# A change to a kernel

A Trainium2 kernel in raw Bass. Each change is traced through the code before it is run; then its result is given, and at the end why.

## The inputs

From the reference program:

~~~python
kernel_name = 'mk_conv_seq_d2_conv_nchw384_r2_5b8438'
~~~

The reference program's inputs, by name, type and shape:

~~~text
x: float32 [16, 192, 56, 56]
L0_conv_pw_w: float32 [192, 192]
L0_conv_pw_g: float32 [192]
L0_conv_pw_b: float32 [192]
L0_conv_pw_m: float32 [192]
L0_conv_pw_v: float32 [192]
L0_conv_dwk_w: float32 [192, 1, 13, 13]
L0_conv_dwk_g: float32 [192]
L0_conv_dwk_b: float32 [192]
L0_conv_dwk_m: float32 [192]
L0_conv_dwk_v: float32 [192]
L0_conv_dw1_w: float32 [192]
L0_conv_dw1_g: float32 [192]
L0_conv_dw1_b: float32 [192]
L0_conv_dw1_m: float32 [192]
L0_conv_dw1_v: float32 [192]
L1_conv_ln1_g: float32 [192]
L1_conv_ln1_b: float32 [192]
L1_conv_ln2_g: float32 [192]
L1_conv_ln2_b: float32 [192]
L1_conv_gamma1: float32 [192]
L1_conv_gamma2: float32 [192]
L1_conv_att_alpha: float32 [4]
L1_conv_att_w1: float32 [192, 1, 1, 1]
L1_conv_att_w3: float32 [192, 1, 3, 3]
L1_conv_att_w5: float32 [192, 1, 5, 5]
L1_conv_att_wk: float32 [192, 192]
L1_conv_att_wv: float32 [192, 192]
L1_conv_att_wr: float32 [192, 192]
L1_conv_att_wo: float32 [192, 192]
L1_conv_sp_decay: float32 [2, 192]
L1_conv_sp_first: float32 [2, 192]
L1_conv_ffn_alpha: float32 [4]
L1_conv_ffn_w1: float32 [192, 1, 1, 1]
L1_conv_ffn_w3: float32 [192, 1, 3, 3]
L1_conv_ffn_w5: float32 [192, 1, 5, 5]
L1_conv_ffn_wk: float32 [768, 192]
L1_conv_ffn_wv: float32 [192, 768]
L1_conv_ffn_wr: float32 [192, 192]
~~~

## The kernel

This version passes the check below. Parts that the changes do not touch are left out, as marked.

~~~python
from contextlib import ExitStack
import concourse.bass as bass
from concourse import mybir
F32 = mybir.dt.float32
F32R = mybir.dt.float32r
ALU = mybir.AluOpType
ACT = mybir.ActivationFunctionType
AX_X = mybir.AxisListType.X
C = 192
W = 56
HW = W * W
CT = 96
KT = C // CT
HID = 4 * C
HT = HID // 128
G = 8
NG = C // G
PJ = W // 2
K13, K5, K3 = 13, 5, 3
PITCH = 62
PXC = 2 * W
PXP = PITCH + W
JC = 4
NCH = PJ // JC
TC = JC * PXC
NQ = NCH
UNITS = 2 * NQ
ROWS_AT = [3, 5, 6, 8, 9, 11, 12]
RESIDUAL_AT = [5, 7, 8, 10, 11, 12, 13]
RING = 4
QT = HW // NQ
QW = W // NQ
LN_EPS = 1e-5
BN_EPS = 1e-5
NEG = -1e30
VEC = ["pw_v", "dwk_v", "dw1_v", "pw_g", "dwk_g", "dw1_g", "pw_b", "dwk_b", "dw1_b",
       "pw_m", "dwk_m", "dw1_m", "dw1_w", "ln1_g", "ln1_b", "ln2_g", "ln2_b", "gamma1", "gamma2",
       "dec0", "dec1", "first0", "first1"]
NV = len(VEC)
V = {n: i for i, n in enumerate(VEC)}
def band(k):
    dmax = (k // 2 + 1) // 2
    centre = 2 * PITCH * dmax + PXP - 1
    return dmax, centre, 2 * centre + 2, 2 * PITCH * 2 * dmax + PXP
def free(ap, pattern, offset=0):
    return bass.AP(ap.tensor, ap.offset + offset, [list(ap.ap[0])] + pattern)
def dram(t, offset, pattern):
    return bass.AP(t.tensor, offset, pattern)
def taps_view(ap, k, centre):
    return free(ap, [[PITCH, k], [1, k]], centre - (k // 2) * (PITCH + 1))
def rounded(ap):
    return ap.bitcast(F32R)
def split_matmul(pe, bank, w, x, start, stop):
    (w_hi, w_lo), (x_hi, x_lo) = ([rounded(p) for p in t] for t in (w, x))
    pe.matmul(bank, w_hi, x_hi, start=start, stop=False)
    pe.matmul(bank, w_hi, x_lo, start=False, stop=False)
    return pe.matmul(bank, w_lo, x_hi, start=False, stop=stop)
class Mem:
    def __init__(self, nc, ctx):
        self.nc, self.ctx = nc, ctx
    def sb(self, name, shape, dt=F32):
        return self.ctx.enter_context(self.nc.sbuf_tensor(name, shape, dt))
    def ps(self, name, shape=(128, 512)):
        return self.ctx.enter_context(self.nc.psum_tensor(name, list(shape), F32))
    def sem(self, name):
        return self.ctx.enter_context(self.nc.semaphore(name))
def pair_batch(t, B, b, offset=None):
    row = B * G * PJ
    return dram(t, b * G * PJ if offset is None else offset, [[row, PXC], [PXC * row, NG], [1, G * PJ]])
def pair_group(t, B, g):
    row = B * G * PJ
    return dram(t, g * PXC * row, [[row, PXC], [1, row]])
def copy_pairs(eng, to, of, signal):
    for r in range(2):
        tile, rest = slice(r * PITCH, r * PITCH + W), r * W
        part = []
        for ap in (to, of):
            dims = [list(d) for d in ap.ap]
            if dims[0][1] == PXP:
                part.append(ap[tile])
            else:
                part.append(bass.AP(ap.tensor, ap.offset + rest * dims[0][0], [[dims[0][0], W]] + dims[1:]))
        eng.dma_start(part[0], part[1]).then_inc(signal, 16)
def by_group(t):
    return t[:, :, :].rearrange("p (g c) j -> p g (c j)", g=NG)
def prepare(nc, ins, keep, wpw, shift_pw, f13_d, f5a_d, f5f_d, sa_d, sf_d, bias_d):
    with ExitStack() as ctx:
# ... lines 88 to 114 left out
        step = m.sem("prep_steps")
# ... lines 116 to 145 left out
        def _(dve):
            done = [0]
            def link(ins_):
                done[0] += 1
                ins_.then_inc(step, 1)
                dve.wait_ge(step, done[0])
# ... lines 152 to 157 left out
            dve.scalar_tensor_tensor(uw[:, :, :], rates[:, :, 2:4], 1.0 / HW,
                                     keep.decay[:, :, :], ALU.mult, ALU.add).then_inc(var_ready, 1)
            dve.wait_ge(root, 2)
            link(dve.reciprocal(sd[:, :, :], sd[:, :, :]))
# ... lines 162 to 210 left out
        def _(act):
# ... lines 212 to 214 left out
            act.wait_ge(var_ready, 3)
            act.activation(keep.bonus[:, :, :], uw[:, :, :], ACT.Exp).then_inc(expo, 1)
            act.wait_ge(step, folds[0])
            act.dma_start(f13_d.rearrange("(k p) n -> p k n", p=CT), f13[:, :, :]).then_inc(stored, 16)
# ... lines 219 to 224 left out
def pointwise(nc, B, x, wpw, shift_pw, xpw_d):
    with ExitStack() as ctx:
# ... lines 227 to 229 left out
        NB = 7
# ... lines 231 to 235 left out
        PAIRS = PJ // 2
        block = ctx.enter_context(nc.Block())
        def load(sp, b, u):
            sp.dma_start(xin[u][:, :, :], dram(x, b * C * HW, [[HW, CT], [CT * HW, KT], [1, HW]])
                         ).then_inc(loaded[u], 16)
        @block.sync
        def _(sp):
            load(sp, 0, 0)
            load(sp, 1, 1)
            with sp.Fori(0, B // 2 - 1) as i:
                for u in range(2):
                    sp.wait_ge(ps_ready, (i * 2 + u + 1) * PAIRS)
                    load(sp, i * 2 + (u + 2), u)
# ... lines 249 to 264 left out
        def _(dve):
            dve.sem_inc(ps_free, NB)
            with dve.Fori(0, B // 2) as i:
                for u in range(2):
                    dve.wait_ge(stored[u], i * 16 + 16)
                    for jp in range(PAIRS):
                        dve.wait_ge(ps_ready, i * (2 * PAIRS) + (u * PAIRS + jp + 1))
                        dve.tensor_tensor(
                            xp[u][:, :, 2 * jp:2 * jp + 2],
                            ps[jp % NB][0:PXC, 0:2 * C].rearrange("p (q c) -> p c q", q=2),
                            free(shift_pw[0:PXC, :], [[1, C], [0, 2]]), ALU.add).then_inc(ps_free, 1)
        @block.scalar
        def _(act):
            for u in range(2):
                act.sem_inc(stored[u], 16)
            with act.Fori(0, B // 2) as i:
                for u in range(2):
                    act.wait_ge(ps_free, i * (2 * PAIRS) + ((u + 1) * PAIRS + NB))
                    act.dma_start(pair_batch(xpw_d, B, i * 2 + u),
                                  by_group(xp[u])
                                  ).then_inc(stored[u], 16)
            for u in range(2):
                act.wait_ge(stored[u], 16 * (B // 2 + 1))
def depthwise(nc, B, name, src, parts, k, f_d, dst, bias_d, stats, flipped=False):
    dmax, centre, length, cols = band(k)
    N = B * PJ
    assert N <= 512
    with ExitStack() as ctx:
# ... lines 293 to 298 left out
        SLOTS = 4
# ... lines 300 to 319 left out
        IN = 32
        BASE = 2 * G
        step_in = PITCH if parts == PXP else W
        def channel(i, n):
            group = n // G
            return group % 2, n % G, i * (2 * G) + (n + 1), i + (group // 2 + 1)
        def rest_of_band(eng, i, n):
            u, cc, _, _ = channel(i, n)
            p = [q[0:parts, :] for q in wp[n % SLOTS]]
            eng.wait_ge(rounded_done, i * (4 * G) + (2 * n + 1))
            eng.tensor_tensor(rounded(p[1]), wt[u][0:parts, cc, :], p[0], ALU.subtract).then_inc(band_split, 1)
        @block.sync
        def _(sp):
            def place(g):
                return [g * (PXC * B * G * PJ), g * G, g * (G * length)]
            def load_input(at, u):
                whole = raw[u][:, :, :, :].rearrange("p b c j -> p (b c j)")
                group = dram(src, at[0], [[B * G * PJ, PXC], [1, B * G * PJ]])
                if parts == PXC:
                    sp.dma_start(whole[0:PXC], group).then_inc(in_loaded[u], 16)
                else:
                    copy_pairs(sp, whole, group, in_loaded[u])
            def load_bias(at, u):
                sp.dma_start(col[u][:, 0, :], dram(bias_d, at[1], [[0, PXP], [1, G]])
                             ).then_inc(in_loaded[u], 16)
            def load_bands(at, u):
                for r in range(2):
                    sp.dma_start(wt[u][r * step_in:r * step_in + W, :, :],
                                 dram(f_d, at[2] + PITCH * r, [[1, W], [length, G], [1, cols]])
                                 ).then_inc(w_loaded[u], 16)
            sp.wait_ge(zeroed, 4 if parts == PXP else 2)
            for u in range(2):
                load_input(place(u), u)
# ... lines 353 to 383 left out
        def _(pool):
            with pool.Fori(0, NG // 2) as i:
                for n in range(2 * G):
                    u, cc, _, _ = channel(i, n)
                    rest_of_band(pool, i, n)
                    pool.wait_ge(rounded_done, i * (4 * G) + (2 * n + 2))
                    p = zp[n % SLOTS]
                    pool.tensor_tensor(rounded(p[1][0:parts]), by_pair(z[u][0:parts, :, cc, :]), p[0][0:parts],
                                       ALU.subtract).then_inc(in_split, 1)
        @block.vector
        def _(dve):
# ... lines 395 to 399 left out
            dve.memset(s1[:, :], 0.0).then_inc(summed, 1)
            dve.memset(s2[:, :], 0.0).then_inc(summed, 1)
            dve.sem_inc(out_read, 2)
            by_pixel = lambda t: t[:, :, :, :].rearrange("p b c j -> p b j c")
            with dve.Fori(0, NG // 2) as i:
                for u in range(2):
                    dve.wait_ge(ps_free, i * (2 * G) + (G * (u + 2)))
                    dve.wait_ge(summed, i * 4 + (2 * u + 2))
                    dve.tensor_reduce(part[0][:, :, :], by_pixel(out[u]), AX_X, ALU.add).then_inc(reduced, 1)
                    dve.wait_ge(reduced, i * 4 + (2 * u + 1))
                    dve.tensor_add(s1[:, :], s1[:, :], flat(part[0])).then_inc(summed, 1)
                    dve.tensor_mul(sq[:, :, :, :], out[u][:, :, :, :], out[u][:, :, :, :]).then_inc(out_read, 1)
                    dve.wait_ge(out_read, i * 2 + (u + 3))
                    dve.tensor_reduce(part[1][:, :, :], by_pixel(sq), AX_X, ALU.add).then_inc(reduced, 1)
                    dve.wait_ge(reduced, i * 4 + (2 * u + 2))
                    dve.tensor_add(s2[:, :], s2[:, :], flat(part[1])).then_inc(summed, 1)
        @block.scalar
        def _(act):
# ... lines 418 to 420 left out
            def round_parts(i, n):
                u, cc, number, loads = channel(i, n)
                act.wait_ge(conv_done, i * (2 * G) + (n + 1 + BASE - SLOTS))
                if cc == 0:
                    act.wait_ge(w_loaded[u], loads * 32)
                    act.wait_ge(in_loaded[u], loads * IN)
                act.activation(rounded(wp[n % SLOTS][0][0:parts, :]), wt[u][0:parts, cc, :], ACT.Copy
                               ).then_inc(rounded_done, 1)
                act.activation(rounded(zp[n % SLOTS][0][0:parts]), by_pair(z[u][0:parts, :, cc, :]), ACT.Copy
                               ).then_inc(rounded_done, 1)
            def groups(i, last):
                for n in range(2 * G):
                    u, cc, _, _ = channel(i, n)
                    if n + AHEAD < 2 * G or not last:
                        round_parts(i, n + AHEAD)
                    if cc == 0:
                        act.wait_ge(stored[u], i * 32 + 32)
                        act.wait_ge(out_read, i * 2 + (u + 1))
                    act.wait_ge(conv_done, i * (2 * G) + (BASE + n + 1))
                    o = out[u][:, :, cc, :]
                    p = ps[cc][0:PXP, 0:N].rearrange("p (j b) -> p b j", b=B)
                    act.activation(o, p, ACT.Gelu, bias=col[u][:, 0, cc:cc + 1]).then_inc(ps_free, 1)
                    if cc == G - 1:
                        act.wait_ge(ps_free, i * (2 * G) + (G * (u + 2)))
                        copy_pairs(act, pair_group(dst, B, i * 2 + u),
                                   out[u][:, :, :, :].rearrange("p b c j -> p (b c j)"), stored[u])
            AHEAD = 3
# ... lines 448 to 454 left out
def omni(nc, B, name, src, f_d, s_d, dst, rs, ms):
    dmax, _, length, cols = band(K5)
    N = B * PJ
    assert N <= 512
    with ExitStack() as ctx:
# ... lines 460 to 464 left out
        SLOTS = 4
        wp = [[m.sb(f"{name}_band{s}_part{n}", [PXP, cols]) for n in range(2)] for s in range(SLOTS)]
        zp = [[m.sb(f"{name}_in{s}_part{n}", [PXP, PJ, B]) for n in range(2)] for s in range(SLOTS)]
        NB = 4
# ... lines 469 to 485 left out
        H = G // 2
        BASE = 2 * G
        W_LOADS, IN_LOADS = 48, 32
        flat = lambda t: t[:, :, :].rearrange("p j b -> p (j b)")
        def channel(i, n):
            group = n // G
            return group % 2, n % G, i * (2 * G) + (n + 1), i + (group // 2 + 1)
        @block.sync
        def _(sp):
            def place(g):
                return [g * (PXC * B * G * PJ), g * (G * length), g * (G * cols)]
            def load_input(at, u):
                whole = raw[u][:, :, :, :].rearrange("p b c j -> p (b c j)")
                group = dram(src, at[0], [[B * G * PJ, PXC], [1, B * G * PJ]])
                copy_pairs(sp, whole, group, in_loaded[u])
            def load_bands(at, u):
                for r in range(2):
                    sp.dma_start(wt[u][r * PITCH:r * PITCH + W, :, :],
                                 dram(f_d, at[1] + PITCH * r, [[1, W], [length, G], [1, cols]])
                                 ).then_inc(w_loaded[u], 16)
                sp.dma_start(wt[u][W:W + 1, :, :], dram(s_d, at[2], [[G * cols, 1], [cols, G], [1, cols]])
                             ).then_inc(w_loaded[u], 16)
# ... lines 508 to 537 left out
        def _(pool):
            with pool.Fori(0, NG // 2) as i:
                for n in range(2 * G):
                    u, cc, number, _ = channel(i, n)
                    pool.wait_ge(in_high, number)
                    p = zp[n % SLOTS]
                    pool.tensor_tensor(rounded(p[1][:, :, :]), z[u][:, cc], p[0][:, :, :], ALU.subtract
                                       ).then_inc(in_split, 1)
# ... lines 546 to 555 left out
            def scale(i, g, half):
                u, _, number, loads = channel(i, g * G)
                part = slice(half * H, (half + 1) * H)
                if half == 0:
                    dve.wait_ge(in_loaded[u], loads * IN_LOADS)
                    dve.wait_ge(conv_done, number + (G - 1))
                dve.tensor_mul(by_image(z[u][:, part]), raw[u][:, :, part, :], free(rs_ps, [[PJ, B], [0, H], [1, PJ]])
                               ).then_inc(scaled, 1)
            def centre_(i, g, half):
                v = z[g % 2][:, half * H:(half + 1) * H].rearrange("p c j b -> p c (j b)")
                dve.wait_ge(scaled, i * 4 + (2 * g + half + 1))
                dve.tensor_sub(v, v, free(ms_ps, [[0, H], [1, N]])).then_inc(centred, 1)
            def rest_of_band(i, n):
                u, cc, number, _ = channel(i, n)
                p = wp[n % SLOTS]
                dve.wait_ge(band_high, number)
                dve.tensor_tensor(rounded(p[1][:, :]), wt[u][:, cc, :], p[0][:, :], ALU.subtract
                                  ).then_inc(band_split, 1)
            def groups(i, last):
                for n in range(2 * G):
                    cc = n % G
                    rest_of_band(i, n)
                    if cc >= H and (n // G == 0 or not last):
                        (scale, centre_)[(cc - H) // 2](i, n // G + 1, cc % 2)
# ... lines 580 to 586 left out
        def _(act):
# ... lines 588 to 590 left out
            def round_parts(i, n):
                u, cc, number, loads = channel(i, n)
                act.wait_ge(conv_done, i * (2 * G) + (n + 1 + BASE - SLOTS))
                if cc == 0:
                    act.wait_ge(w_loaded[u], loads * W_LOADS)
                act.activation(rounded(wp[n % SLOTS][0][:, :]), wt[u][:, cc, :], ACT.Copy).then_inc(band_high, 1)
                act.wait_ge(centred, i * 4 + (2 * (n // G) + cc // H + 1))
                act.activation(rounded(zp[n % SLOTS][0][:, :, :]), z[u][:, cc], ACT.Copy
                               ).then_inc(in_high, 1)
            def groups(i, last):
                for n in range(2 * G):
                    u, cc, _, _ = channel(i, n)
                    if n + AHEAD < 2 * G or not last:
                        round_parts(i, n + AHEAD)
                    if cc == 0:
                        act.wait_ge(stored[u], i * 32 + 32)
                    act.wait_ge(conv_done, i * (2 * G) + (BASE + n + 1))
                    act.activation(out[u][:, :, cc, :], ps[n % NB][0:PXP, 0:N].rearrange("p (j b) -> p b j", b=B),
                                   ACT.Copy).then_inc(ps_free, 1)
                    if cc == G - 1:
                        act.wait_ge(ps_free, i * (2 * G) + (G * (u + 1) + NB))
                        copy_pairs(act, pair_group(dst, B, i * 2 + u),
                                   out[u][:, :, :, :].rearrange("p b c j -> p (b c j)"), stored[u])
            AHEAD = 3
# ... lines 615 to 619 left out
            for u in range(2):
                act.wait_ge(stored[u], 32 * (NG // 2 + 1))
def norm_scales(nc, name, s1, s2, minus_one, s1_d=None, s2_d=None, kept_d=None):
    with ExitStack() as ctx:
        m = Mem(nc, ctx)
# ... lines 625 to 631 left out
        step = m.sem(f"{name}_steps")
# ... lines 633 to 635 left out
        def _(sp):
            if s1_d is not None:
                sp.wait_ge(cleared, 2)
                copy_pairs(sp, s1[:, :], s1_d, loaded)
                copy_pairs(sp, s2[:, :], s2_d, loaded)
            if kept_d is not None:
                copy_pairs(sp, kept_d, s1[:, :], kept)
            sp.wait_ge(step, 5)
            sp.dma_start(s1[W:W + 1, :], minus_one).then_inc(gap_set, 16)
            sp.wait_ge(gap_set, 16)
        @block.vector
        def _(dve):
            if s1_d is not None:
                dve.memset(s1[:, :], 0.0).then_inc(cleared, 1)
                dve.memset(s2[:, :], 0.0).then_inc(cleared, 1)
                dve.wait_ge(loaded, 64)
            dve.tensor_scalar_mul(mean[:, :], s1[:, :], 1.0 / C).then_inc(step, 1)
# ... lines 653 to 657 left out
            dve.wait_ge(step, 3)
            dve.tensor_scalar(s2[:, :], s2[:, :], 0.0, LN_EPS, ALU.max, ALU.add).then_inc(var_ready, 1)
            dve.wait_ge(root, 1)
            dve.reciprocal(s2[:, :], s2[:, :]).then_inc(step, 1)
            dve.wait_ge(step, 4)
            if kept_d is not None:
                dve.wait_ge(kept, 32)
            dve.tensor_mul(s1[:, :], mean[:, :], s2[:, :]).then_inc(step, 1)
        @block.scalar
        def _(act):
            act.wait_ge(var_ready, 1)
            act.activation(s2[:, :], s2[:, :], ACT.Sqrt).then_inc(root, 1)
def transposed(bank, reverse=False):
    s = -1 if reverse else 1
    return free(bank[0:CT, :], [[PXP, JC], [s * PITCH, 2], [s, W]], PXP - 1 if reverse else 0)
def turned(bank, rows):
    return free(bank[0:rows, :], [[PXC, JC], [-1, PXC]], PXC - 1)
def by_pixel(ap):
    return ap.rearrange("p (j r w) -> p j r w", j=JC, r=2)
def attention(nc, B, keep, mix_d, y_d, sy_d, tok_d, s1_d, s2_d):
    LOW, END = 128, C - 128
    TILES = 3 * (B // 2)
    XR = NCH + 2
    CY = C + 1
    with ExitStack() as ctx:
        m = Mem(nc, ctx)
        X0 = m.sb("mix_low", [PXC, LOW, PJ])
        X2 = m.sb("mix_ends", [PXC, 2 * END, PJ])
        Y = m.sb("residual_pairs", [PXC, CY, PJ])
        x_low = m.sb("mixT_low", [LOW, XR, TC])
        x_end = m.sb("mixT_ends", [2 * END, NCH, TC])
        kS = m.sb("k_all", [128, 2, HW])
        vS = m.sb("v_all", [128, 2, HW])
        rS = m.sb("r_all", [128, 4, HW])
        s2 = m.sb("tok_square_sum", [PXC, PJ])
        junk = m.sb("tok_squares", [PXC, C])
        zu_ps = [m.ps(f"proj_ps{i}") for i in range(2)]
        o_ps = [m.ps(f"out_ps{i}") for i in range(2)]
        x_loaded = m.sem("mix_low_loaded")
        ends_loaded = m.sem("mix_ends_loaded")
        y_loaded = m.sem("residual_loaded")
        bank_ready = m.sem("projection_in_psum")
        bank_read = m.sem("projection_evacuated")
        kt_done = m.sem("k_by_column_done")
        sr_done = m.sem("receptance_ready")
        g_done = m.sem("wkv_gated")
        out_ps_ready = m.sem("attention_out_in_psum")
        tok_done = m.sem("tok_done")
        sq_done = m.sem("tok_squared")
        stored = m.sem("tok_stored")
        O = [m.sb(f"run_max{u}", [128, 1 + QT]) for u in range(RING)]
        AX = [m.sb(f"decay_exponent{u}", [128, QT]) for u in range(2)]
        A = [m.ps(f"decay_factor{u}") for u in range(2)]
        E = [m.sb(f"input_factor{u}", [128, QT]) for u in range(RING)]
        EV = [m.sb(f"input_times_v{u}", [128, QT]) for u in range(2)]
        PQ = m.ps("sums_state", (128, 2, 512))
        Q, P = PQ[:, 0, 0:QT], PQ[:, 1, 0:QT]
        decay_ps = PQ[:, 0, QT:QT + 4]
        last = [m.sb(f"sums_last{u}", [128, 2]) for u in range(RING)]
        kept = m.sem("sums_last_kept")
        decay_kept = m.sem("decay_in_psum")
        carry_done = m.sem("run_max_carried")
        o_done = m.sem("run_max_done")
        a_arg = m.sem("decay_exponent_done")
        e_arg = m.sem("input_exponent_done")
        a_exp = m.sem("decay_factor_ready")
        e_exp = m.sem("input_factor_ready")
        ev_done = m.sem("input_times_v_done")
# ... lines 726 to 732 left out
        block = ctx.enter_context(nc.Block())
        def need(eng, sem, value):
            if value > 0:
                eng.wait_ge(sem, value)
        columns_at = [p for p in range(UNITS) if p not in ROWS_AT]
        class Unit:
            def __init__(self, n, step, rows, q, position):
                self.n, self.step, self.rows, self.q, self.position = n, step, rows, q, position
                self.tile = step if rows else step - 1
                self.slot, self.way = n % RING, 0 if rows else 1
                part = 1 if self.tile % 3 == 1 else 0
                self.bonus = keep.bonus[:, part, self.way:self.way + 1]
                self.decay = keep.decay[:, part, self.way:self.way + 1]
                self.decay_ps = decay_ps[:, 2 * part + self.way:2 * part + self.way + 1]
            def count(self, before=0):
                return self.n + 1 - before
        steps, line = [], []
        for step in range(TILES + 1):
# ... lines 751 to 760 left out
        def near(unit, distance):
            n = unit.n + distance
            return line[n] if 0 <= n < len(line) else None
        def turns(step):
            return (2, 1, 0)[step % 3]
        entry = {}
        for step in range(TILES):
# ... lines 768 to 770 left out
                        entry["project", step, t, o] = len(entry)
                if t + 2 < NCH:
                    for half in range(turns(step)):
                        entry["turn", step, t + 2, half] = len(entry)
        def bank(e):
            return zu_ps[e % 2]
        def low_slot(image, t):
            return (NCH * image + t) % XR
        def finished(step):
            pair, kind = divmod(step - 3, 3)
            return 2 * pair + kind if step >= 3 and kind < 2 else None
        def group_at(step, position):
            if step == TILES:
                return position - 1 if position > 0 else None
            return RESIDUAL_AT.index(position) if position in RESIDUAL_AT else None
        def part_of(t, unit):
            if unit.rows:
                return t[:, unit.tile % 2, unit.q * QT:(unit.q + 1) * QT].rearrange("p (a b) -> p a b", b=W)
            by_column = t[:, unit.tile % 2, :].rearrange("p (r w) -> p w r", r=W)
            return by_column[:, unit.q * QW:(unit.q + 1) * QW, :]
        def grid(t):
            return t[:, 0:QT].rearrange("p (a b) -> p a b", b=W)
        @block.sync
        def _(sp):
            row = B * G * PJ
            LG, EG = LOW // G, END // G
            def groups(t, b, first, count):
                return dram(t, b * G * PJ + first * PXC * row, [[row, PXC], [PXC * row, count], [1, G * PJ]])
            def in_groups(t, count):
                return t.rearrange("p (g c) j -> p g (c j)", g=count)
            def load_low(image):
                sp.dma_start(in_groups(X0[:, :, :], LG), groups(mix_d, image, 0, LG)).then_inc(x_loaded, 16)
            def load_ends(pair):
                for n in range(2):
                    sp.dma_start(in_groups(X2[:, n * END:(n + 1) * END, :], EG), groups(mix_d, 2 * pair + n, LG, EG)
                                 ).then_inc(ends_loaded, 16)
            def load_y(image):
                sp.dma_start(in_groups(Y[:, 0:C, :], NG), groups(y_d, image, 0, NG)).then_inc(y_loaded, 16)
                sp.dma_start(Y[:, C, :], dram(sy_d, image * PJ, [[B * PJ, PXC], [1, PJ]])).then_inc(y_loaded, 16)
            def store(image):
                sp.wait_ge(sq_done, PJ * (image + 1))
                sp.dma_start(groups(tok_d, image, 0, NG), in_groups(Y[:, 0:C, :], NG)).then_inc(stored, 16)
                for d, t in ((s1_d, Y[:, C, :]), (s2_d, s2[:, :])):
                    sp.dma_start(dram(d, image * PJ, [[B * PJ, PXC], [1, PJ]]), t).then_inc(stored, 16)
                sp.wait_ge(stored, 48 * (image + 1))
                if image + 1 < B:
                    load_y(image + 1)
            load_low(0)
            load_ends(0)
            load_y(0)
            for step in range(TILES + 2):
                pair, kind = divmod(step, 3)
                if step < TILES and kind < 2 and 2 * pair + kind + 1 < B:
                    sp.wait_ge(bank_ready, entry["turn", step, NCH - 1, turns(step) - 1] + 1)
                    load_low(2 * pair + kind + 1)
                    if kind == 0 and 2 * pair + 2 < B:
                        load_ends(pair + 1)
                if finished(step) is not None:
                    store(finished(step))
        @block.tensor
        def _(pe):
            def turn(step, t):
                for half in range(turns(step)):
                    e = entry["turn", step, t, half]
                    need(pe, bank_read, e - 1)
                    for jj in range(JC):
                        tr = pe.transpose(bank(e)[:, jj * PXC:(jj + 1) * PXC], (X0, X2)[half][:, :, JC * t + jj],
                                          keep.ident[0:PXC, 0:PXC])
                    tr.then_inc(bank_ready, 1)
            def project(step, t):
                pair, kind = divmod(step, 3)
                low = [x_low[:, low_slot(2 * pair + n, t), :] for n in range(2)]
                for o in range(3):
# ... lines 844 to 853 left out
                    pe.matmul(to[:, 0:TC], keep.w_end[:, o, part * 128:(part + 1) * 128], x_end[:, t, :],
                              start=False, stop=True).then_inc(bank_ready, 1)
            def project_out(image, group):
                pair, n = divmod(image, 2)
                att = [rS[:, tile % 4, :] for tile in (3 * pair + 2 * n, 3 * pair + 1)]
# ... lines 859 to 892 left out
        def _(act):
            def mix(step, t, half):
                if t >= NCH or half >= turns(step):
                    return
                e = entry["turn", step, t, half]
                pair, kind = divmod(step, 3)
                to = (x_low[:, low_slot(2 * pair + kind, t), :], x_end[:, t, :])[half]
                act.wait_ge(bank_ready, e + 1)
                act.activation(to, turned(bank(e), 128), ACT.Copy).then_inc(bank_read, 1)
            def evacuate(step, t, o):
                if t == 0 and o == 0:
                    need(act, g_done, step - 1)
                e = entry["project", step, t, o]
                act.wait_ge(bank_ready, e + 1)
                to = (kS[:, step % 2, :], vS[:, step % 2, :], rS[:, step % 4, :])[o]
                act.activation(to[:, TC * t:TC * (t + 1)], bank(e)[:, 0:TC], ACT.Copy).then_inc(bank_read, 1)
            def receptance(step):
                act.wait_ge(bank_read, entry["project", step, NCH - 1, 2] + 1)
                act.activation(rS[:, step % 4, :], rS[:, step % 4, :], ACT.Sigmoid).then_inc(sr_done, 1)
                act.preload_act_table_set("natural_log_exp_and_others")
            def input_factor(unit):
                act.wait_ge(e_arg, unit.count())
                act.activation(E[unit.slot][:, :], E[unit.slot][:, :], ACT.Exp).then_inc(e_exp, 1)
            def decay_factor(unit):
                act.wait_ge(a_arg, unit.count())
                need(act, p_done, unit.count(2))
                act.activation(A[unit.slot % 2][:, 0:QT], AX[unit.slot % 2][:, :], ACT.Exp, bias=unit.decay
                               ).then_inc(a_exp, 1)
            def log(unit):
                e = E[unit.slot][:, :]
                act.wait_ge(d_done, unit.count())
                act.activation(e, e, ACT.Ln).then_inc(ln_done, 1)
            def invert(unit):
                e = E[unit.slot][:, :]
                act.wait_ge(ln_done, unit.count())
                act.activation(e, e, ACT.Exp, scale=-1.0).then_inc(rec_done, 1)
            def column_k(unit):
                if unit is None or unit.rows:
                    return
                if unit.q == 0:
                    act.wait_ge(bank_read, entry["project", unit.tile, NCH - 1, 0] + 1)
                need(act, wkv_done, unit.count(RING))
                act.activation(grid(E[unit.slot]), part_of(kS, unit), ACT.Copy).then_inc(kt_done, 1)
            def squares(image, group):
                for j in range(JC * group, JC * (group + 1)):
                    act.wait_ge(tok_done, image * (PJ // 2) + j // 2 + 1)
                    need(act, sq_done, image * PJ + j)
                    act.activation(junk[:, :], Y[:, 0:C, j], ACT.Square, accum_out=s2[:, j:j + 1]
                                   ).then_inc(sq_done, 1)
            for step in range(TILES + 1):
                done = finished(step)
                rows = step < TILES
                if rows:
                    for half in range(2):
                        mix(step, 0, half)
                if step == 0:
                    for half in range(2):
                        mix(step, 1, half)
                    for t in range(2):
                        for o in range(3):
                            evacuate(step, t, o)
                        for half in range(2):
                            mix(step, t + 2, half)
                    input_factor(line[0])
                    decay_factor(line[0])
                for unit in steps[step]:
# ... lines 959 to 982 left out
                    if done is not None:
                        group = group_at(step, unit.position - 1)
                        if group is not None:
                            squares(done, group)
                if done is not None:
                    if step == TILES:
                        squares(done, NCH - 2)
                    squares(done, NCH - 1)
            for group in range(NCH):
                squares(B - 1, group)
        @block.gpsimd
        def _(pool):
            def exponents(unit):
                need(pool, wkv_done, unit.count(RING))
                pool.wait_ge(o_done, unit.count())
                o, e = O[unit.slot], E[unit.slot]
                k = kS[:, unit.tile % 2, unit.q * QT:(unit.q + 1) * QT] if unit.rows else e[:, :]
                pool.tensor_tensor(e[:, :], k, o[:, 1:1 + QT], ALU.subtract).then_inc(e_arg, 1)
                pool.wait_ge(carry_done, unit.count())
                need(pool, a_exp, unit.count(2))
                pool.tensor_tensor(AX[unit.slot % 2][:, :], o[:, 0:QT], o[:, 1:1 + QT], ALU.subtract
                                   ).then_inc(a_arg, 1)
            def weigh(unit):
                if unit.rows:
                    pool.wait_ge(bank_read, entry["project", unit.tile, unit.q, 1] + 1)
                    need(pool, wkv_done, unit.count(2))
                else:
                    pool.wait_ge(wkv_done, max(unit.count(2), unit_of[unit.tile, True, NQ - 1].count()))
                pool.wait_ge(e_exp, unit.count())
                pool.tensor_tensor(grid(EV[unit.slot % 2]), grid(E[unit.slot]), part_of(vS, unit), ALU.mult
                                   ).then_inc(ev_done, 1)
            def divide(unit):
                pool.wait_ge(n_done, unit.count())
                pool.wait_ge(rec_done, unit.count())
                pool.tensor_tensor(part_of(vS, unit), grid(EV[unit.slot % 2]), grid(E[unit.slot]), ALU.mult
                                   ).then_inc(wkv_done, 1)
            exponents(line[0])
# ... lines 1020 to 1031 left out
        def _(dve):
            dve.tensor_copy(decay_ps, keep.decay[:, :, :].rearrange("p k n -> p (k n)")).then_inc(decay_kept, 1)
            dve.wait_ge(decay_kept, 1)
            def run_max(unit):
                if unit.rows:
                    dve.wait_ge(bank_read, entry["project", unit.tile, unit.q, 0] + 1)
                    k = kS[:, unit.tile % 2, unit.q * QT:(unit.q + 1) * QT]
                else:
                    dve.wait_ge(kt_done, unit.tile * NQ + unit.q + 1)
                    k = E[unit.slot][:, :]
                o = O[unit.slot]
                if unit.q == 0:
                    dve.memset(o[:, 0:1], NEG).then_inc(carry_done, 1)
                    start = NEG
                else:
                    former = unit_of[unit.tile, unit.rows, unit.q - 1]
                    dve.wait_ge(o_done, former.count())
                    start = O[former.slot][:, QT:QT + 1]
                    dve.tensor_copy(o[:, 0:1], start).then_inc(carry_done, 1)
                dve.tensor_tensor_scan(o[:, 1:1 + QT], free(unit.decay_ps, [[0, QT]]), k, start,
                                       ALU.add, ALU.max).then_inc(o_done, 1)
            def scan(unit, n, state, added):
                start = last[unit_of[unit.tile, unit.rows, unit.q - 1].slot][:, n:n + 1] if unit.q else 0.0
                return dve.tensor_tensor_scan(state, A[unit.slot % 2][:, 0:QT], added[:, :], start,
                                              ALU.mult, ALU.add)
            def sums(unit):
                dve.wait_ge(e_exp, unit.count())
                dve.wait_ge(a_exp, unit.count())
                need(dve, kept, unit.count(1))
                need(dve, d_done, unit.count(1))
                scan(unit, 0, Q, E[unit.slot]).then_inc(q_done, 1)
                dve.wait_ge(ev_done, unit.count())
                need(dve, n_done, unit.count(1))
                scan(unit, 1, P, EV[unit.slot % 2]).then_inc(p_done, 1)
            def outputs(unit):
                e, ev = E[unit.slot][:, :], EV[unit.slot % 2][:, :]
                dve.wait_ge(q_done, unit.count())
                dve.scalar_tensor_tensor(e, e, unit.bonus, Q, ALU.mult, ALU.add
                                         ).then_inc(d_done, 1)
                dve.wait_ge(p_done, unit.count())
                dve.scalar_tensor_tensor(ev, ev, unit.bonus, P, ALU.mult, ALU.add
                                         ).then_inc(n_done, 1)
                dve.tensor_copy(last[unit.slot][:, :], PQ[:, :, QT - 1]).then_inc(kept, 1)
            def gate(tile):
                r = rS[:, tile % 4, :]
                dve.wait_ge(sr_done, tile + 1)
                dve.wait_ge(wkv_done, unit_of[tile, False, NQ - 1].count())
                dve.tensor_tensor(r, vS[:, tile % 2, :], r, ALU.mult).then_inc(g_done, 1)
            def add_residual(image, group):
                if group == 0:
                    dve.wait_ge(y_loaded, 32 * (image + 1))
                for jp in (2 * group, 2 * group + 1):
                    dve.wait_ge(out_ps_ready, image * (PJ // 2) + jp + 1)
                    y = Y[:, :, 2 * jp:2 * jp + 2]
                    dve.tensor_tensor(y, o_ps[jp % 2][0:PXC, 0:2 * CY].rearrange("p (q c) -> p c q", q=2), y, ALU.add
                                      ).then_inc(tok_done, 1)
            for n in range(2):
                run_max(line[n])
            for step in range(TILES + 1):
                done = finished(step)
                for unit in steps[step]:
                    if unit.position == 1 and step > 1:
                        gate(step - 2)
                    sums(unit)
                    outputs(unit)
                    if near(unit, 2) is not None:
                        run_max(near(unit, 2))
                    if done is not None:
                        group = group_at(step, unit.position)
                        if group is not None:
                            add_residual(done, group)
            add_residual(B - 2, NCH - 1)
            gate(TILES - 1)
            for group in range(NCH):
                add_residual(B - 1, group)
def feed_forward(nc, B, ins, keep, mix_d, tok_d, out):
    C0, C1 = 128, C - 128
    with ExitStack() as ctx:
        m = Mem(nc, ctx)
        X = [m.sb(f"ffn_mix{u}", [PXC, C, PJ]) for u in range(2)]
        T = [m.sb(f"ffn_tok{u}", [PXC, C, PJ]) for u in range(2)]
        wk = [m.sb(f"ffn_wk{n}", [128, HID]) for n in range(2)]
        wr = [m.sb(f"ffn_wr{n}", [128, C]) for n in range(2)]
        wv = m.sb("ffn_wv", [128, HT, C])
        gam = m.sb("gamma2", [128, C])
        wk_hi = [m.sb(f"ffn_wk{n}_high", [128, HID]) for n in range(2)]
        wk_lo = [m.sb(f"ffn_wk{n}_rest", [128, HID]) for n in range(2)]
        WIDE = C + C
        wr_parts = [m.sb(f"ffn_wr{n}_parts", [128, WIDE]) for n in range(2)]
        wv_parts = m.sb("ffn_wv_parts", [128, HT, WIDE])
        HI, LO, HI_LO, HI1 = slice(0, C0), slice(2 * C1 + C0, WIDE), slice(C0, 2 * C1 + C0), slice(C0, C)
# ... lines 1123 to 1125 left out
        KW = 3
# ... lines 1127 to 1163 left out
        CH = 2 * NCH
        W_LOADS = 128
        def hidden_bank(n, h):
            return h_ps[((HT + 1) * n + 1 + h) % 2]
        def r_bank(n):
            return h_ps[(HT + 1) * n % 2]
        @block.tensor
        def _(pe):
            pe.wait_ge(w_split, 8)
            def turn(i, n, src, banks, free_sem, ready):
                u, t = n // NCH % 2, n % NCH
                pe.wait_ge(free_sem, i * (CH * 2) + (2 * n + 2))
                for c in range(2):
                    rows, part = ((C0, slice(0, C0)), (C1, slice(C0, C)))[c]
                    for jj in range(JC):
                        tr = pe.transpose(banks[c][0:rows, jj * PXC:(jj + 1) * PXC],
                                          src[u][:, part, JC * t + jj], keep.ident[0:PXC, 0:PXC])
                    tr.then_inc(ready, 1)
            def product(bank, w, x, start, stop=False):
                return pe.matmul(bank, rounded(w), rounded(x), start=start, stop=stop)
            def of_input(n, bank, w0_hi, w0_lo, w1_hi, w1_lo):
                hi, lo = x0[n % 2]
                end = x1[n % 2]
                product(bank, w0_hi, hi[:, :], True)
                product(bank, w0_hi, lo[:, :], False)
                product(bank, w0_lo, hi[:, :], False)
                product(bank, w1_hi, end[:, :], False)
                return product(bank, w1_lo, end[:, :], False, True)
            def images(i, last):
                for n in range(CH):
# ... lines 1194 to 1211 left out
                    if n + 1 < CH or not last:
                        if (n + 1) % NCH == 0:
                            pe.wait_ge(x_loaded[(n + 1) // NCH % 2], i * 16 + (16 if n + 1 < CH else 32))
                        turn(i, n + 1, X, z_ps, xl_ready, zt_ready)
                    if n % NCH == 0:
# ... lines 1217 to 1240 left out
        def _(act):
# ... lines 1242 to 1250 left out
            def high_of_mix(i, n):
                act.wait_ge(zt_ready, i * (CH * 2) + (2 * n + 1))
                act.activation(rounded(x0[n % 2][0][:, :]), turned(z_ps[0], C0), ACT.Copy).then_inc(xh_ready, 1)
                act.wait_ge(zt_ready, i * (CH * 2) + (2 * n + 2))
                act.activation(rounded(x1[n % 2][0:C1, :]), turned(z_ps[1], C1), ACT.Copy).then_inc(xh_ready, 1)
            def images(i, last):
                for n in range(CH):
# ... lines 1258 to 1265 left out
                    for h in range(HT):
                        act.wait_ge(relu_done, i * (CH * HT) + (HT * n + h + 1 + HT))
                        act.activation(whole[h % KW][:, :], whole[h % KW][:, :], ACT.Square).then_inc(kk_ready, 1)
                        act.wait_ge(kk_ready, i * (CH * HT) + (HT * n + h + 1))
                        act.activation(rounded(kk[n % 2][0][:, h, :]), whole[h % KW][:, :], ACT.Copy
# ... lines 1271 to 1281 left out
        def _(pool):
# ... lines 1283 to 1297 left out
            def images(i, last):
                for n in range(CH):
                    for h in range(HT):
                        pool.wait_ge(kh_ready, i * (CH * HT) + (HT * n + h + 1))
                        pool.tensor_tensor(rounded(kk[n % 2][1][:, h, :]), whole[h % KW][:, :],
                                           kk[n % 2][0][:, h, :], ALU.subtract).then_inc(kl_ready, 1)
            with pool.Fori(0, B // 2 - 1) as i:
                images(i, False)
            images(B // 2 - 1, True)
        @block.vector
        def _(dve):
# ... lines 1309 to 1313 left out
            for to, of in ((end[:, C:C + C1], end[:, C0:C]), (end[:, LO], end[:, HI]),
                           (wk_lo[1][C1:128, :], wk_hi[1][C1:128, :])):
                dve.tensor_tensor(rounded(to), of, of, ALU.subtract).then_inc(w_split, 1)
            dve.sem_inc(relu_done, HT)
            dve.sem_inc(gv_done, 4)
# ... lines 1319 to 1323 left out
            def rest_of_mix(i, n):
                hi, lo = x0[n % 2]
                end = x1[n % 2]
                dve.wait_ge(xh_ready, i * (CH * 2) + (2 * n + 1))
                dve.tensor_tensor(rounded(lo[:, :]), turned(z_ps[0], C0), hi[:, :], ALU.subtract).then_inc(xl_ready, 1)
                dve.wait_ge(xh_ready, i * (CH * 2) + (2 * n + 2))
                dve.tensor_tensor(rounded(end[C1:2 * C1, :]), turned(z_ps[1], C1), end[0:C1, :], ALU.subtract
                                  ).then_inc(xl_ready, 1)
# ... lines 1332 to 1368 left out
            def load(b, u):
                sp.dma_start(by_group(X[u]), pair_batch(mix_d, B, b)).then_inc(x_loaded[u], 16)
                sp.dma_start(by_group(T[u]), pair_batch(tok_d, B, b)).then_inc(t_loaded[u], 16)
            def images(i, reload):
                for n in range(CH):
                    u, t = n // NCH, n % NCH
                    at = [i * (2 * C * HW) + (u * C * HW + t * TC + c * C0 * HW) for c in range(2)]
                    if reload:
                        at = [sp.snap(a) for a in at]
                    sp.wait_ge(res_done, i * (CH * 2) + (2 * n + 2 + 2))
                    for c in range(2):
                        sp.dma_start(dram(out, at[c], [[HW, (C0, C1)[c]], [1, TC]]), res[n % 2][c][:, :]
                                     ).then_inc(stored[n % 2], 16)
                    if t == NCH - 1 and reload:
                        load(i * 2 + (u + 2), u)
# ... lines 1384 to 1391 left out
    def __init__(self, outer, m):
        self.ident = outer.sb("identity", [PXP, PXP])
        self.w_low = m.sb("kvr_weights_low", [128, 3, C])
        self.w_end = m.sb("kvr_weights_ends", [128, 3, 3 * 128])
        self.wo = m.sb("attention_out_weights", [128, 3, C + 1])
        self.decay = m.sb("wkv_decay", [128, 2, 2])
        self.bonus = m.sb("wkv_bonus", [128, 2, 2])
def build(nc, B, ins, out, debug=None):
    scratch = lambda name, shape: (debug or {}).get(name) or nc.dram_tensor(name, shape, F32).ap()
# ... lines 1401 to 1478 left out
def kernel(**inputs):
    import concourse.bacc as bacc
    from concourse.bass_utils import run_bass_kernel_spmd
    arrays = layout(inputs)
    B = arrays["x"].shape[0]
    nc = bacc.Bacc("TRN2", target_bir_lowering=False, num_devices=1)
    ins = {n: nc.dram_tensor(n, a.shape, mybir.dt.from_np(a.dtype), kind="ExternalInput").ap()
           for n, a in arrays.items()}
    out = nc.dram_tensor("out", [B, C, W, W], F32, kind="ExternalOutput").ap()
    build(nc, B, ins, out)
    return run_bass_kernel_spmd(nc, [arrays], core_ids=[0]).results[0]["out"]
~~~

## The check

Each version is built for the chip and then run in the instruction-level simulator with its race detector on. The run must end, and the outputs must be finite and agree with the reference within bounds. A version can fail by a data race, a semaphore race, a deadlock, NaN or inf, wrong values, a read of memory that it has not written, or a refusal by the build. The simulator fills memory that was never written with NaN and refuses most reads of bytes that still belong to an earlier tile.

## Change 1, to the kernel above

~~~diff
--- before.py
+++ after.py
@@ -690,7 +690,7 @@
         vS = m.sb("v_all", [128, 2, HW])
         rS = m.sb("r_all", [128, 4, HW])
         s2 = m.sb("tok_square_sum", [PXC, PJ])
-        junk = m.sb("tok_squares", [PXC, C])
+        squared = m.sb("tok_squares", [PXC, C, JC])
         zu_ps = [m.ps(f"proj_ps{i}") for i in range(2)]
         o_ps = [m.ps(f"out_ps{i}") for i in range(2)]
         x_loaded = m.sem("mix_low_loaded")
@@ -703,10 +703,11 @@
         g_done = m.sem("wkv_gated")
         out_ps_ready = m.sem("attention_out_in_psum")
         tok_done = m.sem("tok_done")
-        sq_done = m.sem("tok_squared")
+        squared_ready = m.sem("tok_squared")
+        sq_done = m.sem("tok_squares_summed")
         stored = m.sem("tok_stored")
         O = [m.sb(f"run_max{u}", [128, 1 + QT]) for u in range(RING)]
-        AX = [m.sb(f"decay_exponent{u}", [128, QT]) for u in range(2)]
+        AX = m.sb("decay_exponent", [128, QT])
         A = [m.ps(f"decay_factor{u}") for u in range(2)]
         E = [m.sb(f"input_factor{u}", [128, QT]) for u in range(RING)]
         EV = [m.sb(f"input_times_v{u}", [128, QT]) for u in range(2)]
@@ -783,6 +784,12 @@
             if step == TILES:
                 return position - 1 if position > 0 else None
             return RESIDUAL_AT.index(position) if position in RESIDUAL_AT else None
+        def squares_before(step, position):
+            if step < TILES and position < 2:
+                former, group = finished(step - 1), NCH - 2 + position
+                return (former, group) if former is not None else None
+            image, group = finished(step), group_at(step, position - 2)
+            return (image, group) if image is not None and group is not None else None
         def part_of(t, unit):
             if unit.rows:
                 return t[:, unit.tile % 2, unit.q * QT:(unit.q + 1) * QT].rearrange("p (a b) -> p a b", b=W)
@@ -808,7 +815,7 @@
                 sp.dma_start(in_groups(Y[:, 0:C, :], NG), groups(y_d, image, 0, NG)).then_inc(y_loaded, 16)
                 sp.dma_start(Y[:, C, :], dram(sy_d, image * PJ, [[B * PJ, PXC], [1, PJ]])).then_inc(y_loaded, 16)
             def store(image):
-                sp.wait_ge(sq_done, PJ * (image + 1))
+                sp.wait_ge(sq_done, NCH * (image + 1))
                 sp.dma_start(groups(tok_d, image, 0, NG), in_groups(Y[:, 0:C, :], NG)).then_inc(stored, 16)
                 for d, t in ((s1_d, Y[:, C, :]), (s2_d, s2[:, :])):
                     sp.dma_start(dram(d, image * PJ, [[B * PJ, PXC], [1, PJ]]), t).then_inc(stored, 16)
@@ -916,7 +923,7 @@
             def decay_factor(unit):
                 act.wait_ge(a_arg, unit.count())
                 need(act, p_done, unit.count(2))
-                act.activation(A[unit.slot % 2][:, 0:QT], AX[unit.slot % 2][:, :], ACT.Exp, bias=unit.decay
+                act.activation(A[unit.slot % 2][:, 0:QT], AX[:, :], ACT.Exp, bias=unit.decay
                                ).then_inc(a_exp, 1)
             def log(unit):
                 e = E[unit.slot][:, :]
@@ -934,11 +941,10 @@
                 need(act, wkv_done, unit.count(RING))
                 act.activation(grid(E[unit.slot]), part_of(kS, unit), ACT.Copy).then_inc(kt_done, 1)
             def squares(image, group):
-                for j in range(JC * group, JC * (group + 1)):
-                    act.wait_ge(tok_done, image * (PJ // 2) + j // 2 + 1)
-                    need(act, sq_done, image * PJ + j)
-                    act.activation(junk[:, :], Y[:, 0:C, j], ACT.Square, accum_out=s2[:, j:j + 1]
-                                   ).then_inc(sq_done, 1)
+                act.wait_ge(tok_done, image * (PJ // 2) + 2 * (group + 1))
+                need(act, sq_done, image * NCH + group)
+                act.activation(squared[:, :, :], Y[:, 0:C, JC * group:JC * (group + 1)], ACT.Square
+                               ).then_inc(squared_ready, 1)
             for step in range(TILES + 1):
                 done = finished(step)
                 rows = step < TILES
@@ -999,8 +1005,8 @@
                 k = kS[:, unit.tile % 2, unit.q * QT:(unit.q + 1) * QT] if unit.rows else e[:, :]
                 pool.tensor_tensor(e[:, :], k, o[:, 1:1 + QT], ALU.subtract).then_inc(e_arg, 1)
                 pool.wait_ge(carry_done, unit.count())
-                need(pool, a_exp, unit.count(2))
-                pool.tensor_tensor(AX[unit.slot % 2][:, :], o[:, 0:QT], o[:, 1:1 + QT], ALU.subtract
+                need(pool, a_exp, unit.count(1))
+                pool.tensor_tensor(AX[:, :], o[:, 0:QT], o[:, 1:1 + QT], ALU.subtract
                                    ).then_inc(a_arg, 1)
             def weigh(unit):
                 if unit.rows:
@@ -1085,6 +1091,10 @@
                     y = Y[:, :, 2 * jp:2 * jp + 2]
                     dve.tensor_tensor(y, o_ps[jp % 2][0:PXC, 0:2 * CY].rearrange("p (q c) -> p c q", q=2), y, ALU.add
                                       ).then_inc(tok_done, 1)
+            def sum_squares(image, group):
+                dve.wait_ge(squared_ready, image * NCH + group + 1)
+                dve.tensor_reduce(s2[:, JC * group:JC * (group + 1)], squared[:, :, :].rearrange("p c j -> p j c"),
+                                  AX_X, ALU.add).then_inc(sq_done, 1)
             for n in range(2):
                 run_max(line[n])
             for step in range(TILES + 1):
@@ -1094,6 +1104,9 @@
                         gate(step - 2)
                     sums(unit)
                     outputs(unit)
+                    squares_of = squares_before(step, unit.position)
+                    if squares_of is not None:
+                        sum_squares(*squares_of)
                     if near(unit, 2) is not None:
                         run_max(near(unit, 2))
                     if done is not None:
@@ -1102,8 +1115,13 @@
                             add_residual(done, group)
             add_residual(B - 2, NCH - 1)
             gate(TILES - 1)
+            for group in range(NCH - 3, NCH):
+                sum_squares(B - 2, group)
             for group in range(NCH):
                 add_residual(B - 1, group)
+                if group > 0:
+                    sum_squares(B - 1, group - 1)
+            sum_squares(B - 1, NCH - 1)
 def feed_forward(nc, B, ins, keep, mix_d, tok_d, out):
     C0, C1 = 128, C - 128
     with ExitStack() as ctx:
~~~

### Trace

1. Hunks, in order.
- `junk` [PXC, C] becomes `squared` [PXC, C, JC].
- Semaphore `squared_ready` is new. `sq_done` stays but is raised by other code. `AX` shrinks from two tiles to one.
- `squares_before(step, position)` maps DVE positions to (image, group).
- `store` waits for `sq_done >= NCH * (image + 1)`.
- `decay_factor` reads the single `AX`.
- `squares` is one ACTIVATE per group of four j columns, with no accumulator output.
- `exponents` waits for `a_exp` at `unit.count(1)` and writes the single `AX`.
- `sum_squares` on DVE reduces `squared` into four columns of `s2`. It is called in the step loop after `outputs`, and in the tail.

2. Space. `squared` adds 3072 - 768 = 2304 B and `AX` gives back 1792 B, so the net growth is 512 B per partition. Printed tiles of `attention`, in bytes: X0 14336, X2 14336, Y 21616, x_low 9*448*4 = 16128, x_end 12544, kS 25088, vS 25088, rS 50176, s2 112, squared 3072, O 7184, AX 1792, E 7168, EV 3584, last 32. The sum is 202256. `keep` adds ident 472, w_low 2304, w_end 4608, wo 2316, decay and bonus 32, which is 9732. The total is 211988. The Trainium skill's SBUF page gives about 208 KiB usable, so about 800 B remain. Rounding each tile to 32 B would cost about 300 B more. It fits on the printed lines, although allocations in `build` are left out.

3. Does every group get exactly one sum, in order? `RESIDUAL_AT` is [5, 7, 8, 10, 11, 12, 13]. For step < TILES, `group_at(step, position - 2)` hits at positions 7, 9, 10, 12, 13 for groups 0 to 4. Groups 5 and 6 fall to positions 0 and 1 of the next step, through `finished(step - 1)` and `NCH - 2 + position`. For image 0 that is step 3 and then step 4; for image 1, step 4 and then step 5. Step 3 itself has `finished(2)` = None, so nothing extra is summed. At step TILES, positions 3 to 6 give groups 0 to 3, and the tail `range(NCH - 3, NCH)` gives 4, 5, 6. Image B-1 sums group - 1 after each add, then group 6. That is seven increments per image, matching `NCH * (image + 1)`.

4. Is the new data ordered? ACT waits for `tok_done >= image*14 + 2*(group + 1)`. Each group holds two `jp` adds, so group 0 needs 2 and group 6 needs 14; the four Y columns are final. DVE waits for `squared_ready >= image*7 + group + 1` before reading. The next overwrite of `squared` waits for `sq_done >= image*7 + group`, meaning every earlier reduce is complete. For the first group the value is 0, and `need` skips it over an unused buffer.

5. Can `s2` be overwritten while the store DMA still reads it? `sum_squares(k+1, 0)` follows `add_residual(k+1, 0)` on DVE, and that one waited for `y_loaded >= 32*(k+2)`. SP issues that load only after `stored >= 48*(k+1)`, the full count of three DMAs. The store itself waits for all seven reduces, and through them for ACT's reads of Y. The memory is safe.

6. Operands and values. The ACTIVATE reads Y as 192 by 4 and writes an output of the same shape in SBUF. The reduce reads `p j c`, folds 192 values along X and writes [PXC, 4], so it stays in the free dimension. Column C of Y is excluded by `0:C`, as before. All is fp32, and no PSUM bank is touched. Columns 4g to 4g+3 of `s2` are all covered over seven groups.

7. Single `AX`. For unit n the pool waits for `a_exp >= n`, which is completion of `decay_factor(n-1)`, the last reader. ACT waits for `a_arg >= n+1` before reading. For n = 0 the wait is skipped. The overwrite is ordered.

8. Does that wait close a cycle? `exponents(n+1)` needs `decay_factor(n)`, which needs `a_arg` of n and `p_done` of n-2. `e_arg` is raised before the new wait, so `input_factor(n+1)` is not held by it. `run_max(n+1)` comes after `outputs(n-1)` on DVE, so `weigh(n-1)` must already precede `exponents(n+1)`. The pool order of `divide` and the ACT place of `column_k` are left out. The printed dependencies show no cycle.

9. Does the ACT/DVE handshake deadlock? ACT runs `squares` for group g at the position after its residual. Group 2 (residual at 8) runs at ACT position 9 and needs sum 1, at DVE position 9. DVE must first finish `sums` and `outputs` of unit 9. These need its exponentials, and `line[0]` is primed before the loop, which suggests that each iteration prepares the next unit. They also need `ev_done`, from pool `weigh(9)`. That needs `wkv_done` of unit 7 and the V chunk evacuated for q = 4. The evacuation lines are left out, but in step 0 chunks 0 and 1 are evacuated ahead before the loop. Group 4 (ACT 12, sum 3 at DVE 12) and group 5 (ACT 13, sum 4 at DVE 13) have the same form.

10. Step boundary: `squares(done, 6)` after step 3 needs sum 5, at DVE step 4 position 0. DVE gets there after `add_residual(done, 6)`, already required by `tok_done`, plus `sums` and `outputs` of that column unit. Its `weigh` needs `wkv_done` of the last row unit at position 12, whose inversion precedes this point if it belongs to its own iteration. `sum_squares` stands before `run_max(near(unit, 2))`, so a later `column_k` is not needed. No cycle is visible.

11. Tail: `squares(B-2, 5)` needs sum 4. DVE performs it after `add_residual(B-2, 6)` and `gate(TILES-1)`, neither of which waits for squares. Sums 5 and 6 alternate with ACT. `add_residual(B-1, 0)` then waits for the Y load, which follows the store after sum 6. Afterwards `squares(g)` needs add g and sum g-1, and DVE issues add g+1 before sum g, so both advance.

12. Weighing. No fault was found. The riskiest new access is the overwrite of the one-buffer `squared`, closed by `need(act, sq_done, image * NCH + group)`; the single `AX` is closed by `need(pool, a_exp, unit.count(1))`. The remaining risk lies in the left-out ACT and pool schedules and in the space margin of about 800 B. The forecast is a pass.

Verdict before the run: it passes the check (chance of passing: 82 in 100).

### Result

The version passed the check. It also gave the right result on a Trainium2 chip.

## Why change 1 passed

A near version deadlocked:

~~~text
DeadlockException: Deadlock detected!
simulate(): machine quiescent with 43 timeline(s) still parked — deadlock:
  core 0 I-11570: parked on SemWait { wait: SyncWait { sync_type: semaphore, id: 161, ant_name: Some("tok_squares_summed"), wait_mode: sem_ge_imm, wait_value: Some(103), wait_reg: None }, receive_overhead_ns: 8 }
  core 0 I-22167: parked on SemWait { wait: SyncWait { sync_type: semaphore, id: 160, ant_name: Some("tok_squared"), wait_mode: sem_ge_imm, wait_value: Some(104), wait_reg: None }, receive_overhead_ns: 7 }
[cut]
~~~

From that version to this one:

~~~diff
--- before.py
+++ after.py
@@ -1116,5 +1116,5 @@
             add_residual(B - 2, NCH - 1)
             gate(TILES - 1)
-            for group in range(NCH - 2, NCH):
+            for group in range(NCH - 3, NCH):
                 sum_squares(B - 2, group)
             for group in range(NCH):
~~~

The tail of the DVE schedule could break most easily. At step TILES, `group_at(step, position - 2)` gives `sum_squares` only groups 0 to 3 of image B-2, so the tail must sum groups 4, 5 and 6. `for group in range(NCH - 3, NCH)` with NCH = 7 does exactly that.

The near version had `range(NCH - 2, NCH)`, which skips group 4. The message fits that line: 103 = 14 * 7 + 5 is ACT's `need(act, sq_done, image * NCH + group)` for image 14 (B-2 with B = 16), group 5. 104 = 14 * 7 + 5 + 1 is DVE's `squared_ready` wait for the same group. By the code, `sq_done` stops at 98 + 4 = 102. ACT will not write group 5 until group 4 is summed, and DVE waits to sum group 5.

The deciding rule comes from the code: each ACT write of the single `squared` buffer needs all earlier sums, so every group needs exactly one DVE increment, issued in group order. The message confirms the two parked waits. The single `AX` is kept safe by `need(pool, a_exp, unit.count(1))`.

The trace in hindsight. The forecast was right. Step 3 decided it: step-loop positions 3 to 6 at step TILES give groups 0 to 3, and the tail gives 4, 5, 6. Step 11 then places sum 4 ahead of the sums of groups 5 and 6, the exact spot where the near version stopped.

The space total recounts to 211988 B, leaving about 800 B.

Steps 2, 8, 9 and 10 rested partly on left-out lines (`build`, the ACT and Pool loops), and step 9 on a guess about priming. The result settles the doubts of space and of deadlock in those schedules. Step 12 named the buffer overwrite as riskiest rather than the tail count.

To carry over. When a per-item handshake on one buffer is moved into a staggered schedule, list for the last items which the loop positions reach and which the tail must add. Each must be signalled exactly once and in order, since one skipped item stops both engines.
